# Mamba selective scan block followed by RWKV channel mixing, with layer norms

A Trainium2 kernel in raw Bass, and a series of changes to it. Each change is traced through the code, then its result is given.

The kernel walks 16 chunks of 512 tokens, four to a sequence, and in each chunk runs 16 state columns through a scan whose last values pass to the next chunk of the sequence in `carry`. The scalar engine writes the decay factors with `exps` into three PSUM banks of `da_ps`, the Pool engine multiplies by B in `times_b`, and the vector engine scans. Split columns are scanned in place in PSUM and multiplied by C on the vector engine, while whole columns are scanned into the `hg` ring and multiplied by C on the Pool engine (half of the very last one on the vector engine). Between the columns, stage tables such as `ACT_TURN`, `VEC_TURN` and `PE_TURN` fix at which place each engine handles the projections, norms and channel mixing of neighbouring chunks, in three shared `work` banks. Explicit semaphores with counts computed by functions such as `splits`, `kept_splits` and `use_of` order the engines.

## The inputs

The reference program's inputs, by name, type and shape:

~~~text
L0_attn_x_in: float32 [4, 2048, 256]
L0_attn_W_in: float32 [256, 512]
L0_attn_W_x: float32 [256, 288]
L0_attn_W_dt: float32 [256, 256]
L0_attn_b_dt: float32 [256]
L0_attn_A_log: float32 [256, 16]
L0_attn_D_param: float32 [256]
L0_attn_W_out: float32 [256, 256]
L0_attn_ln_g: float32 [256]
L0_attn_ln_b: float32 [256]
L0_ffn_W_r: float32 [256, 256]
L0_ffn_W_k: float32 [256, 256]
L0_ffn_W_v: float32 [256, 256]
L0_ffn_mu_r: float32 [256]
L0_ffn_mu_k: float32 [256]
~~~

## The kernel

This version passes the check below. Parts that the changes do not touch are left out, as marked.

~~~python
from contextlib import ExitStack
import concourse.bass as bass
from concourse import mybir
P = 128
BATCH, LEN, D = 4, 2048, 256
NS = 16
LC = 512
TB = LC // P
KH = D // P
CPB = LEN // LC
NT = BATCH * CPB
EPS = 1e-5
GN = 4
GROUPS = NS // GN
BG = 2
X_RING = 4
H_RING = 8
DA_BANKS = 3
B_LEAD, C_LAG, Y_LAG = 3, 1, 2
HEAD_COLS = 2
SPLITS = [[0, 2, 5, 6, 8, 11, 12, 14], [0, 2, 3, 5, 6, 8, 11, 12, 14]]
LAST_SPLIT = [0, 5, 6, 11, 12]
F32 = mybir.dt.float32
ALU = mybir.AluOpType
ACT = mybir.ActivationFunctionType
LN_EXP = "natural_log_exp_and_others"
SOFTPLUS = "softplus"
EXP_TANH = "exp_and_others"
ACT_TURN = dict(norm1=3, prev=3, xnT1=4, xnT0=4, hT1=5, bc=6, hT0=7, sp=10, gT0=10, k0=11, z0=11, sum1=15, z1=15,
                sq1=16, tanh=17, ln_exp=20, gT1=20, rs1=21, x0=21, x1=22, sq21=23, sq20=24, rs2=24, k1=26, square=26,
                sum30=26, sum31=27, sum3_set=28, sq3=28, rs3=29, ev0=31, ev1=31, norm3=31)
VEC_TURN = dict(mix1=6, mix0=9, gate=9, z0=12, z1=16, u0=19, u1=22, x21=25, x20=25, v0=31, v1=31)
PE_TURN = dict(hT1=0, xnT1=0, xnT0=0, hT0=1, bc=1, dt0=2, dt1=2, k0=2, z0=3, gT0=3, r0=4, z1=4, r1=4, x0=5, x1=6,
               gT1=6, wo1=7, wo0=7, k1=8, xa1=9, xa0=9, xD=11, v0=11, v1=11, xo0=12, xo1=12)
BANK = dict(k1=0, dt0=1, gT0=1, dt1=0, gT1=2, z1=1, hT1=0, k0=2, r1=2, bc=1, v0=0, xnT0=1, wo1=2, xnT1=2, hT0=2,
            wo0=1, x0=1, x1=0, z0=0, r0=0, v1=1)
ACT_HEAD = dict(xnT0=12, xnT1=20, bc=29, sp=29)
VEC_HEAD = dict(u0=1, small=15, second=18, u1=18, ffn=31)
PE_HEAD = dict(xnT0=3, xnT1=4, bc=5, dt0=10, x0=12, x1=14, ffn=14, dt1=14, z0=15, z1=15)
ACT_TAIL = dict(prev=2, hT1=3, k1=3, hT0=3, gT1=5, gT0=7, tanh=10, sq21=11, sq20=13, rs2=13, k0=14, late_prev=15,
                square=15, sum31=16, sum30=16, sum3_set=17, rs3=18, norm3=18, sq3=18, ev1=18, late_hT0=19,
                late_hT1=19, ev0=22, late_k0=24, late_k1=25, late_square=27, late_tanh=31, late_ev0=31, late_ev1=31)
VEC_TAIL = dict(mix0=2, mix1=3, gate=3, x21=15, x20=15, v1=16, v0=18, late_mix1=20, late_mix0=20, late_v0=30,
                late_v1=30)
PE_TAIL = dict(hT0=0, hT1=0, k1=2, r0=3, gT0=3, gT1=3, r1=3, wo0=4, wo1=4, k0=4, xa0=5, xa1=5, xD=6, v0=6, v1=6,
               xo1=7, late_hT0=8, late_hT1=9, xo0=9, late_r1=10, late_k0=10, late_k1=11, late_r0=11, late_v0=12,
               late_v1=12, late_xo1=15, late_xo0=15)
TAIL_BANK = dict(gT0=0, late_k1=0, late_hT1=1, late_r0=1, late_v0=0, late_k0=0, wo1=2, hT0=2, gT1=1, late_v1=1,
                 late_hT0=0, r0=2, late_r1=2, wo0=1, r1=1, k1=1, v1=1, v0=2, hT1=0, k0=0)
W_BANKS = 3
def made(cols, n):
    return sum(c <= n for c in cols)
def ends(i):
    return (i + 1) % CPB == 0
def runs_of(cols):
    runs = []
    for n in cols:
        if runs and len(runs[-1]) == 1 and runs[-1][0] == n - 1 and n % H_RING:
            runs[-1].append(n)
        else:
            runs.append([n])
    return runs
def need(eng, sem, count):
    if count > 0:
        eng.wait_ge(sem, count)
def mamba_rwkv_layer(nc, x_in, W_in, W_x, W_dt, b_dt, A_log, D_param, W_out, ln_g, ln_b,
                     W_r, W_k, W_v, mu_r, mu_k, out):
    x_v = x_in.rearrange("b (c j p) d -> (b c) p j d", p=P, j=TB)
    out_v = out.rearrange("b (c j p) d -> (b c) p j d", p=P, j=TB)
    bc_dram = nc.dram_tensor("bc_rows_dram", (NT, 2 * NS, LC), F32).ap()
    def halves(w):
        return w.rearrange("(k p) n -> p k n", p=P)
    def column(v):
        return v.rearrange("(k p) -> p k", p=P)
    with ExitStack() as ctx:
        def sb(name, *shape):
            return ctx.enter_context(nc.sbuf_tensor(name, list(shape), F32))
        def ps(name, *shape):
            return ctx.enter_context(nc.psum_tensor(name, list(shape), F32))
        def sem(name):
            return ctx.enter_context(nc.semaphore(name))
# ... lines 82 to 134 left out
        W_LOADS = 9
# ... lines 136 to 148 left out
        START_BANKS = ([y_ps[:, m, :] for m in range(KH)] + [work[W_BANKS - 1][:, :]]
# ... lines 150 to 182 left out
        UNITS = sorted(BANK, key=PE_TURN.get)
        HEAD_UNITS = sorted([unit for unit in BANK if unit in PE_HEAD], key=PE_HEAD.get)
        TAIL_UNITS = sorted(TAIL_BANK, key=PE_TAIL.get)
        MID = [unit for unit in UNITS if unit[:-1] in ("gT", "wo")]
        END = [unit for unit in UNITS if unit[:-1] in ("hT", "r", "k", "v")]
        LATE = ["late_" + unit for unit in END]
        PRE = [unit for unit in UNITS if unit not in MID + END]
        def at_start(t):
            return t == -1
        def at_end(t):
            return t == NT - 1
        def of_step(t, head, turn, tail):
            return head if at_start(t) else tail if at_end(t) else turn
        def bank_of(t, unit):
            return TAIL_BANK[unit] if at_end(t) else BANK[unit]
        def order_of(t):
            return of_step(t, HEAD_UNITS, UNITS, TAIL_UNITS)
        def units_of(t, b):
            on = (PRE if 0 <= t <= NT - 2 else []) + (MID if t >= 1 else []) + (END if t >= 2 else []) + (LATE if at_end(t) else [])
            return [unit for unit in order_of(t) if unit in on and bank_of(t, unit) == b]
        def use_of(t, unit):
            if at_start(t):
                return HEAD_UNITS.index(unit) + 1
            b = bank_of(t, unit)
            return sum(len(units_of(v, b)) for v in range(t)) + units_of(t, b).index(unit) + 1
        def bank(t, unit):
            return START_BANKS[HEAD_UNITS.index(unit) % len(START_BANKS)] if at_start(t) else work[bank_of(t, unit)]
        def ready_sem(t, unit):
            return s["start_ready"] if at_start(t) else work_ready[bank_of(t, unit)]
        def read_sem(t, unit):
            return s["start_read"] if at_start(t) else work_read[bank_of(t, unit)]
        def need_ready(eng, t, unit):
            need(eng, ready_sem(t, unit), use_of(t, unit))
        def need_read(eng, t, unit):
            need(eng, read_sem(t, unit), use_of(t, unit))
        def last_uses(t, units):
            return {0 if at_start(t) else bank_of(t, unit): unit for unit in sorted(units, key=order_of(t).index)}.items()
        def need_all_read(eng, t, units):
            for _, unit in last_uses(t, units):
                need_read(eng, t, unit)
        def need_all_ready(eng, t, units):
            for _, unit in last_uses(t, units):
                need_ready(eng, t, unit)
# ... lines 226 to 233 left out
        def by_block(b):
            return b[:, :].rearrange("p (s d) -> p s d", d=D)
        def by_half(b):
            return b[:, :].rearrange("p (k n) -> p k n", k=KH)
        GT_LAST = K_LAST = [da_ps[:, v, :] for v in range(2)]
        WO_LAST = R_LAST = [da_ps[:, 2, :], work[0][:, :]]
        HT_LAST = [y_ps[:, v, :] for v in range(2)]
        V_LAST = [work[1 + v][:, :] for v in range(2)]
        def v_block(v, b):
            return by_block(V_LAST[v] if v == 0 or b == 0 else HT_LAST[0])[:, b, :]
# ... lines 244 to 247 left out
        def steps(eng, step, close):
# ... lines 249 to 255 left out
            close()
        def column_at(t, par, n, scan, pre, mid):
            if n >= NS:
                return (t + 1, 1 - par, n - NS) if pre else None
            if n < 0:
                return (t - 1, 1 - par, n + NS) if mid else None
            return (t, par, n) if scan else None
        def c_of(n):
            return c_ring[:, n // GN % BG, n % GN:n % GN + 1, :]
        def da_of(n, h):
            return da_ps[:, (KH * n + h) % DA_BANKS, :]
        def da_both(n):
            at = KH * n % DA_BANKS
            return da_ps[:, at:at + KH, :]
        def da_before(n, h):
            at = KH * n + h
            if at >= DA_BANKS:
                return at - DA_BANKS
            return max(m for m in range(KH * NS) if m % DA_BANKS == at) - KH * NS
        def ended(t, end, late):
            return ([("", t - 2)] if end else []) + ([("late_", t - 1)] if late else [])
        LAST = NT - 1
        TOKENS = [slice(0, LC // 2), slice(LC // 2, LC)]
        def split_of(i):
            return LAST_SPLIT if i == LAST else SPLITS[i % 2]
        def whole_of(i):
            return [n for n in range(NS) if n not in split_of(i)]
        def splits(i, n):
            return sum(len(split_of(j)) for j in range(i)) + made(split_of(i), n) if i >= 0 else 0
        def wholes(i, n):
            return sum(len(whole_of(j)) for j in range(i)) + made(whole_of(i), n) if i >= 0 else 0
        def kept_splits(i, n):
            return sum(len(split_of(j)) for j in range(i) if not ends(j)) + made(split_of(i), n) if i >= 0 else 0
        def kept_wholes(i, n):
            return sum(len(whole_of(j)) for j in range(i) if not ends(j)) + made(whole_of(i), n) if i >= 0 else 0
        def column_before(i, n, h):
            at = da_before(n, h) // KH
            return (i, at) if at >= 0 else (i - 1, at + NS)
        @block.sync
        def _(sp):
# ... lines 296 to 309 left out
            def slot_before(i, g):
                return (i, g - BG) if g >= BG else (i - 1, g + BG)
            def load_b(i, g, first=False):
                if first and g == 0:
                    sp.dma_start(b_ring[:, 0, HEAD_COLS:GN, :],
                                 bc_dram[0, HEAD_COLS:GN, :].partition_broadcast(P)).then_inc(b_loaded[0], 16)
                    return
                if not first:
                    before, at = slot_before(i, g)
                    last = GN * at + GN - 1
# ... lines 320 to 322 left out
            def load_c(i, g, first=False):
                if not first:
                    before, at = slot_before(i, g)
                    last = GN * at + GN - 1
                    need(sp, s["g_vec"], splits(before, last))
                    need(sp, s["g_pool"], wholes(before, last))
                sp.dma_start(c_ring[:, g % BG, :, :],
                             bc_dram[i, NS + GN * g:NS + GN * g + GN, :].partition_broadcast(P)).then_inc(c_loaded[g], 16)
            def step(t, par, pre=False, scan=False, mid=False, end=False, late=False, more=False):
                start = t == -1
                if mid:
                    sp.dma_start(xres[:, 1 - par, :, :], x_v[t - 1]).then_inc(s["xres_loaded"], 16)
                if scan:
                    if not (t == 0):
                        load_c(t, 1)
                if more:
                    need(sp, s["xn_done"], t + 2)
                    sp.dma_start(x_tok[:, :, :], x_v[t + 2]).then_inc(s["x_loaded"], 16)
                if scan:
                    load_b(t, 2)
                    load_c(t, 2)
                    load_b(t, 3)
                if pre:
                    need(sp, s["bc_rows_done"], t + 2)
                    sp.dma_start(bc_dram[t + 1], bc_rows[:, :]).then_inc(s["bc_stored"], 16)
                if scan:
                    load_c(t, 3)
                if scan and not late:
                    if mid:
                        for _, unit in last_uses(t, ["wo0", "wo1"]):
                            need_ready(sp, t, unit)
                    sp.dma_start(res[:, :, :], xn_tok[:, par, :, :]).then_inc(s["res_set"], 16)
                if pre:
                    need(sp, s["bc_stored"], 16 * (t + 2))
                    if start:
                        need(sp, s["setup_ev"], 4)
                    load_b(t + 1, 0, start)
                    load_c(t + 1, 0, start)
                    load_b(t + 1, 1, start)
                    if start:
                        load_c(0, 1, True)
                for mark, c in ended(t, end, late):
                    for v in range(2):
                        need_read(sp, t, f"{mark}v{v}")
                    sp.dma_start(out_v[c], r_out[:, :, :]).then_inc(s["out_stored"], 16)
                    if late and c == LAST - 2:
                        sp.dma_start(xres[:, LAST % 2, :, :], x_v[LAST]).then_inc(s["xres_loaded"], 16)
                        need(sp, s["dbx_done"], NS * LAST + GN * (GROUPS - 1))
                        sp.dma_start(w_r_raw, halves(W_r)).then_inc(s["w_r_loaded"], 16)
            def close():
                sp.wait_ge(last_out[0], 1)
                sp.dma_start(out_v[LAST][:, 0:2, :], r_out[:, 0:2, :]).then_inc(s["out_stored"], 16)
                for j in range(2):
                    sp.wait_ge(last_out[1], j + 1)
                    sp.dma_start(out_v[LAST][:, 2 + j, :], r_out[:, 2 + j, :]).then_inc(s["out_stored"], 16)
            steps(sp, step, close)
            sp.wait_ge(s["out_stored"], 16 * (NT + 2))
        @block.gpsimd
        def _(pool):
            pool.memset(ident[:, :], 0.0).then_inc(s["ident0"], 1)
            pool.wait_ge(s["ident0"], 1)
            pool.affine_select(out=ident[:, :], in_=ident[:, :], compare_op=ALU.not_equal, fill=1.0, base=0,
# ... lines 385 to 392 left out
            def times_b(i, ip, n):
# ... lines 394 to 400 left out
                for m in range(KH):
                    need(pool, s[f"u{m}_done"], i + 1)
                need(pool, s["scan_done"], KH * (NS * i + n - X_RING + 1))
                b = b_ring[:, n // GN % BG, n % GN:n % GN + 1, :]
                if i == 0 and n == 0:
# ... lines 406 to 409 left out
            def times_c(i, n):
                need(pool, c_loaded[n // GN], 16 * (i + 1))
                if i == 0 and n == 0:
                    pool.wait_ge(s["w_loaded"], 16 * W_LOADS)
                if ends(i):
                    need(pool, s["scan_done"], KH * (NS * i + n + 1))
                else:
                    need(pool, s["carry_saved"], kept_wholes(i, n))
                part = hg[:, n % H_RING, :, :]
                pool.tensor_tensor(part, part, c_of(n).to_broadcast([P, KH, LC]), ALU.mult).then_inc(s["g_pool"], 1)
            def step(t, par, pre=False, scan=False, mid=False, end=False, late=False, more=False):
                nxt = 1 - par
                for n in range(NS):
                    ahead = column_at(t, par, n + B_LEAD, scan, pre, mid)
                    if ahead:
                        times_b(*ahead)
                    behind = column_at(t, par, n - C_LAG, scan, pre, mid)
                    if behind and behind[2] in whole_of(behind[0]):
                        times_c(behind[0], behind[2])
                    if late and n == NS - 1:
                        for m in range(NS - C_LAG, NS - 1):
                            if m in whole_of(t):
                                times_c(t, m)
            def close():
# ... lines 434 to 436 left out
                pool.wait_ge(c_loaded[GROUPS - 1], 16 * NT)
                pool.wait_ge(s["scan_done"], KH * NS * NT - 1)
                part = hg[:, (NS - 1) % H_RING, 0:1, :]
                pool.tensor_tensor(part, part, c_of(NS - 1), ALU.mult).then_inc(s["g_pool"], 1)
            steps(pool, step, close)
        @block.scalar
        def _(act):
# ... lines 444 to 448 left out
            def norm(dst, src, rs, nm, done):
                for j in range(len(dst)):
                    last = act.activation(dst[j], src[j], ACT.Identity, scale=rs[j], bias=nm[j])
                last.then_inc(done, 1)
            def sums(src, ln, spare):
                for j in range(TB):
                    last = act.activation(spare[:, j, :], src[:, j, :], ACT.Copy, scale=-1.0 / D,
                                          accum_out=nm[ln][:, j:j + 1])
                last.then_inc(ln_sum[ln], 1)
            def squares(src, ln, spare, count):
                need(act, ln_sum[ln], count)
                for j in range(TB):
                    last = act.activation(spare[:, j, :], src[:, j, :], ACT.Square, bias=nm[ln][:, j:j + 1],
                                          accum_out=sq[ln][:, j:j + 1])
                last.then_inc(ln_sq[ln], 1)
            def rsqrt(ln, count, parts=1):
# ... lines 465 to 468 left out
                if ln in nr:
                    need(act, ln_rs[ln], count)
                    for j in range(TB):
                        last = act.activation(nr[ln][:, j:j + 1], nm[ln][:, j:j + 1], ACT.Copy, scale=rs[ln][:, j:j + 1])
                    last.then_inc(ln_nr[ln], 1)
            def first_rsqrt(c):
                act.wait_ge(ln_sq[1], c + 1)
                act.activation(lv[1][:, :], first_mean[c][:, :, 1], ACT.Ln, bias=eps[:, 0:1]).then_inc(ln_lv[1], 1)
                act.wait_ge(ln_lv[1], c + 1)
                act.activation(rs[1][:, :], lv[1][:, :], ACT.Exp, scale=-0.5).then_inc(ln_rs[1], 1)
            def folded_weight(m, dst, src):
                act.wait_ge(s["setup_pe"], m + 1)
                act.activation(dst, src, ACT.Copy).then_inc(s["setup_ev"], 1)
            def blocks_of(a, at=range(TB)):
                return [a[:, j, :] for j in at]
            def scalars_of(a, at=range(TB)):
                return [a[:, j:j + 1] for j in at]
            def read_before(n):
                return sum(unit[0] != "z" for unit in HEAD_UNITS) + sum(unit[0] == "z" for unit in HEAD_UNITS) * (n > NS)
            def exps(i, ip, n, h):
                if i == 0 and n == 0:
                    act.wait_ge(s["start_read"], read_before(NS - 1 + h))
                    act.wait_ge(s["a_set"], 1)
                elif n == 0:
                    need_all_read(act, i - 1, ["dt0", "dt1"])
                j, at = column_before(i, n, h)
                if at in split_of(j):
                    if ends(j):
                        need(act, s["g_vec"], splits(j, at))
                    else:
                        need(act, s["carry_split"], kept_splits(j, at))
                else:
                    need(act, s["scan_done"], KH * NS * i + da_before(n, h) + 1)
                act.activation(da_of(n, h), delta[:, ip, h, :], ACT.Exp,
                               scale=a_neg[:, h, n:n + 1]).then_inc(s["da_ready"], 1)
            def keep_carries(t, run):
                need(act, s["scan_done"], KH * (NS * t + run[-1] + 1))
                slot, k = run[0] % H_RING, len(run)
                act.activation(carry[:, run[0]:run[0] + k, :], hg[:, slot:slot + k, :, LC - 1],
                               ACT.Copy).then_inc(s["carry_saved"], k)
            def step(t, par, pre=False, scan=False, mid=False, end=False, late=False, more=False):
                nxt = 1 - par
                start = t == -1
                def evacuate(v, unit, dst):
                    need_ready(act, v, unit)
                    act.activation(dst, bank(v, unit)[:, :], ACT.Copy).then_inc(read_sem(v, unit), 1)
                def from_pre(unit, dst):
                    evacuate(t, unit, dst)
                def relu_k(m, mark):
                    need_ready(act, t, f"{mark}k{m}")
                    if mark:
                        need_all_ready(act, t, ["v0", "v1"])
                    act.activation(kact[:, m, :], bank(t, f"{mark}k{m}")[:, :],
                                   ACT.Relu).then_inc(read_sem(t, f"{mark}k{m}"), 1)
                def softplus(m):
                    need_ready(act, t, f"dt{m}")
                    act.activation(delta[:, nxt, m, :], bank(t, f"dt{m}")[:, :], ACT.Softplus,
                                   bias=bdt[:, m:m + 1]).then_inc(read_sem(t, f"dt{m}"), 1)
                def scale_x(m):
                    need(act, s["y_added"], NS * (t - 1) + PE_TURN["xD"] - Y_LAG + 1)
                    need_ready(act, t, f"x{m}")
                    need(act, s[f"u{m}_done"], t + 2)
                    act.activation(xT[:, nxt, m, :], bank(t, f"x{m}")[:, :], ACT.Copy,
                                   scale=d_par[:, m:m + 1]).then_inc(read_sem(t, f"x{m}"), 1)
                def first_column(m):
                    act.wait_ge(s["b_turned"], m + 1)
                    act.activation(b_ring[:, 0, m, :], work[1 - m][:, :], ACT.Copy).then_inc(s["b_begun"], 1)
                def hT_in(m, mark, c):
                    b = bank(t, f"{mark}hT{m}")
                    need(act, s["prev_done"], c + 1)
                    need_ready(act, t, f"{mark}hT{m}")
                    act.activation(xk[:, m, 1:LC + 1], b[:, :], ACT.Copy, scale=omk[:, m:m + 1])
                    act.activation(h_of[:, m, 1:LC + 1], b[:, :], ACT.Copy).then_inc(mixed_prev[m], 1)
                def tanh_z(v, m, to):
                    need_ready(act, v, f"z{m}")
                    act.activation(zs[:, to, 2 * m:2 * m + 2, :], by_block(bank(v, f"z{m}")), ACT.Tanh).then_inc(s[f"tanh{m}_done"], 1)
                def tanh_r(mark, c):
                    need(act, s["out_stored"], 16 * c)
                    for v in range(2):
                        need_ready(act, t, f"{mark}r{v}")
                        act.activation(r_out[:, 2 * v:2 * v + 2, :], by_block(bank(t, f"{mark}r{v}")), ACT.Tanh,
                                       scale=0.5).then_inc(read_sem(t, f"{mark}r{v}"), 1)
                def at(stage):
                    return place == of_step(t, ACT_HEAD, ACT_TURN, ACT_TAIL)[stage]
                for place in range(2 * NS):
                    n, half = place // KH, place % KH
                    ahead = column_at(t, par, n + 1, scan, pre, mid)
                    if ahead:
                        exps(*ahead, half)
                    if place == 0 and mid and not ends(t - 1):
                        for run in runs_of(whole_of(t - 1)):
                            if run[-1] == NS - 1:
                                keep_carries(t - 1, run)
                    if scan and not ends(t):
                        for run in runs_of(whole_of(t)):
                            if place == KH * (run[-1] + 1):
                                keep_carries(t, run)
                    if start and place == 0:
                        folded_weight(0, w_inT, by_half(work[0]))
                        folded_weight(1, wxT, by_half(work[1]))
                        act.wait_ge(s["a_loaded"], 48)
                        act.activation(a_exp, a_neg[:, :, :].rearrange("p k n -> p (k n)"), ACT.Exp).then_inc(s["a_exped"], 1)
                        first_rsqrt(0)
                        act.preload_act_table_set(SOFTPLUS)
                        folded_weight(2, w_dtx[:, :, :], by_half(work[0]))
                        folded_weight(3, w_bc[:, :, :], work[2][:, 0:KH * 2 * NS].rearrange("p (k n) -> p k n", k=KH))
                    if t == 0 and place == 0:
                        first_rsqrt(1)
                    if t == 0 and place == 2:
                        act.preload_act_table_set(EXP_TANH)
                        for m in range(2):
                            tanh_z(-1, m, par)
                    if t == 0 and place == 4:
                        act.wait_ge(s["w_loaded"], 16 * W_LOADS)
                        act.wait_ge(s["ident_done"], 1)
                        for k in range(KH):
                            act.activation(b_wide[:, k, :], ident[:, :], ACT.Identity, scale=0.0,
                                           bias=b_col[:, k:k + 1]).then_inc(s["b_set"], 1)
                    if more and not start and at("sum1"):
                        need(act, s["x_loaded"], 16 * (t + 3))
                        sums(x_tok, 1, spare)
                    if more and not start and at("sq1"):
                        squares(x_tok, 1, spare, t + 1)
                    if more and not start and at("rs1"):
                        rsqrt(1, t + 3)
                    if pre and t > 0 and at("norm1"):
                        need(act, ln_nr[1], t)
                        need(act, s["res_set"], 16 * t)
                        norm(blocks_of(xn_tok[:, nxt, :, :]), blocks_of(x_tok), scalars_of(rs[1]),
                             scalars_of(nr[1]), s["xn_done"])
                    for m in range(2):
                        if pre and at(f"xnT{m}"):
                            from_pre(f"xnT{m}", xnT[:, m, :])
                    for mark, c in ended(t, end, late):
                        if at(mark + "prev"):
                            for m in range(KH):
                                need(act, mixed_prev[m], c + 1)
                            if mark:
                                need_all_ready(act, t, ["k0", "k1", "r0", "r1"])
                            act.activation(mixed[:, :, :, 0], mixed[:, :, :, LC], ACT.Copy,
                                           scale=0.0 if c % CPB == 0 else 1.0).then_inc(s["prev_done"], 1)
                        for m in range(2):
                            if at(f"{mark}hT{m}"):
                                hT_in(m, mark, c)
                    if pre and at("bc"):
                        need_ready(act, t, "bc")
                        need(act, s["bc_stored"], 16 * (t + 1))
                        act.activation(bc_rows[:, :], bank(t, "bc")[0:2 * NS, :],
                                       ACT.Copy).then_inc(read_sem(t, "bc"), 1)
                        need_read(act, t, "bc")
                        act.sem_inc(s["bc_rows_done"], 1)
                    if pre and not start and at("sp"):
                        act.preload_act_table_set(SOFTPLUS)
                        for m in range(2):
                            softplus(m)
                        act.preload_act_table_set(EXP_TANH)
                    for mark, c in ended(t, end, late):
                        if at(mark + "tanh"):
                            if late:
                                act.preload_act_table_set(EXP_TANH)
# ... lines 629 to 647 left out
                    for m in range(2):
                        if mid and at(f"gT{m}"):
                            need_ready(act, t, f"gT{m}")
                            act.activation(gated[:, m, :], bank(t, f"gT{m}")[:, :],
                                           ACT.Copy).then_inc(read_sem(t, f"gT{m}"), 1)
                    for v in range(2):
                        if mid and at(f"sq2{v}"):
# ... lines 655 to 681 left out
                    if mid and at("sum3_set"):
                        need_all_read(act, t, ["wo0", "wo1"])
                        act.activation(nm[3][:, :], sum3[:, :], ACT.Copy, scale=-1.0 / D).then_inc(ln_sum[3], 1)
                    if mid and at("sq3"):
                        squares(xres[:, nxt, :, :], 3, h_tok, t)
# ... lines 687 to 692 left out
                    for mark, c in ended(t, end, late):
                        for v in range(2):
                            if at(f"{mark}ev{v}"):
                                need(act, out_ready[v], c + 1)
                                act.activation(r_out[:, 2 * v:2 * v + 2, :], by_block(bank(t, f"{mark}v{v}")),
                                               ACT.Copy).then_inc(read_sem(t, f"{mark}v{v}"), 1)
            def close():
                xr = h_of
                def kept(v):
                    act.wait_ge(last_turned[v], 1)
                    act.activation(gated[:, :, TOKENS[v]], by_half(GT_LAST[v]), ACT.Copy).then_inc(last_kept[v], 1)
                def norm2(v):
                    act.wait_ge(last_wo[v], 1)
# ... lines 706 to 714 left out
                    act.activation(rs[2][:, part], lv[2][:, part], ACT.Exp, scale=-0.5).then_inc(last_rs2[v], 1)
                def norm3(v):
                    part = slice(2 * v, 2 * v + 2)
                    act.wait_ge(last_mean[v], 1)
                    act.activation(lv[3][:, part], mean_var[:, part, 1], ACT.Ln, bias=eps[:, 0:1]).then_inc(last_lv3[v], 1)
                    act.wait_ge(last_lv3[v], 1)
                    act.activation(rs[3][:, part], lv[3][:, part], ACT.Exp, scale=-0.5).then_inc(last_rs3[v], 1)
                def share(v, part, om, mixed_before):
# ... lines 723 to 725 left out
                    for m in range(KH):
                        act.activation(part[:, m, 1 + TOKENS[v].start:1 + TOKENS[v].stop], by_half(HT_LAST[v])[:, m, :],
                                       ACT.Copy, scale=om[:, m:m + 1]).then_inc(last_share[v], 1)
                def relu(v):
                    act.wait_ge(last_k[v], 1)
                    act.activation(kact[:, :, TOKENS[v]], by_half(K_LAST[v]), ACT.Relu).then_inc(last_relu[v], 1)
                    act.wait_ge(last_relu[v], 1)
                    act.activation(kact[:, :, TOKENS[v]], kact[:, :, TOKENS[v]], ACT.Square).then_inc(last_kact[v], 1)
                def tanh(v):
                    act.wait_ge(last_r[v], 1)
                    act.activation(r_out[:, 2 * v:2 * v + 2, :], by_block(R_LAST[v]), ACT.Tanh, scale=0.5).then_inc(last_tanh[v], 1)
                for m in range(KH):
                    act.wait_ge(mixed_prev[m], NT)
                act.activation(xk[:, :, 0], xk[:, :, LC], ACT.Copy).then_inc(s["first_share"], 1)
                for m in range(KH):
                    act.activation(xr[:, m, 0:1], xr[:, m, LC:LC + 1], ACT.Copy, scale=omr[:, m:m + 1]).then_inc(s["first_share"], 1)
                act.wait_ge(s["first_share"], 1 + KH)
                kept(0)
# ... lines 744 to 750 left out
                act.wait_ge(s["w_r_turned"], 1)
                act.activation(w_r_last, w_r_bank, ACT.Copy).then_inc(s["w_r_set"], 1)
                relu(0)
                share(1, xk, omk, 0)
# ... lines 755 to 761 left out
        def _(dve):
# ... lines 763 to 774 left out
            def halve_w_z():
                dve.wait_ge(s["w_z_loaded"], 16)
                dve.tensor_scalar(w_in[:, :, D:], w_in[:, :, D:], 0.5, None, ALU.mult).then_inc(s["w_z_halved"], 1)
            def first_norm(c):
                dve.wait_ge(ln_rs[1], c + 1)
                for j in range(TB):
                    last = dve.tensor_scalar(xn_tok[:, c, j, :], x_tok[:, j, :], first_mean[c][:, j, 0:1], rs[1][:, j:j + 1],
                                             ALU.subtract, ALU.mult)
                last.then_inc(s["xn_done"], 1)
# ... lines 784 to 797 left out
            def small_constants():
                dve.wait_ge(s["a_exped"], 1)
                dve.tensor_scalar(a_neg[:, :, :].rearrange("p k n -> p (k n)"), a_exp, -1.0, None,
                                  ALU.mult).then_inc(s["a_set"], 1)
# ... lines 802 to 812 left out
            def scans(t, n):
                if not t == n == 0:
                    need(dve, s["dbx_done"], NS * t + n + 1)
                first = t % CPB == 0
                if not first and n in split_of(t - 1):
                    need(dve, s["carry_split"], kept_splits(t - 1, n))
                elif not first:
                    need(dve, s["carry_saved"], kept_wholes(t - 1, n))
                need(dve, s["y_added"], NS * t + n - H_RING + 1)
                for h in range(KH):
                    if t == n == 0:
                        need(dve, s["dbx_done" if h else "dbx_begun"], 1)
                    need(dve, s["da_ready"], KH * (NS * t + n) + h + 1)
                    out = da_of(n, h) if n in split_of(t) else hg[:, n % H_RING, h, :]
                    dve.tensor_tensor_scan(out, da_of(n, h), dbx[:, n % X_RING, h, :],
                                           0.0 if first else carry[:, n, h:h + 1], ALU.mult, ALU.add).then_inc(s["scan_done"], 1)
            def times_c(t, n):
                need(dve, c_loaded[n // GN], 16 * (t + 1))
                need(dve, s["scan_done"], KH * (NS * t + n + 1))
                dve.tensor_tensor(hg[:, n % H_RING, :, :], da_both(n), c_of(n).to_broadcast([P, KH, LC]),
                                  ALU.mult).then_inc(s["g_vec"], 1)
                if not ends(t):
                    dve.tensor_copy(carry[:, n, :], da_both(n)[:, :, LC - 1]).then_inc(s["carry_split"], 1)
            def step(t, par, pre=False, scan=False, mid=False, end=False, late=False, more=False):
                nxt = 1 - par
                start = t == -1
                def affine(v):
                    b = by_block(bank(t, f"wo{v}"))
                    need(dve, ln_rs[2], t)
                    for j in range(2):
                        at_j = 2 * v + j
                        last = dve.scalar_tensor_tensor(b[:, j, :], b[:, j, :], rs[2][:, at_j:at_j + 1], g_all[:, :],
                                                        ALU.mult, ALU.mult)
                    last.then_inc(ln2_g[v], 1)
                def times_x(m):
                    need_read(dve, t, f"dt{m}")
                    need_ready(dve, t, f"x{m}")
                    dve.tensor_tensor(u[:, nxt, m, :], bank(t, f"x{m}")[:, :], delta[:, nxt, m, :],
                                      ALU.mult).then_inc(s[f"u{m}_done"], 1)
                def silu(v, m, to):
                    need_ready(dve, v, f"z{m}")
                    need(dve, s[f"tanh{m}_done"], v + 2)
                    part = zs[:, to, 2 * m:2 * m + 2, :]
                    dve.scalar_tensor_tensor(part, part, 1.0, by_block(bank(v, f"z{m}")), ALU.add,
                                             ALU.mult).then_inc(read_sem(v, f"z{m}"), 1)
# ... lines 858 to 863 left out
                def out_of(v, mark):
                    b = by_block(bank(t, f"{mark}v{v}"))
                    part = r_out[:, 2 * v:2 * v + 2, :]
                    need_read(dve, t, f"{mark}r{v}")
                    need_ready(dve, t, f"{mark}v{v}")
                    dve.scalar_tensor_tensor(b, part, 1.0, b, ALU.add, ALU.mult).then_inc(s[f"gv{v}_done"], 1)
                def at(stage):
                    return place == of_step(t, VEC_HEAD, VEC_TURN, VEC_TAIL)[stage]
                for place in range(2 * NS):
                    n, after = place // 2, place % 2
                    if scan and not after:
                        scans(t, n)
                    if scan and after and n in split_of(t):
                        times_c(t, n)
                    if start and place == 0:
                        first_moments(0)
                        first_norm(0)
                        halve_w_z()
                    if start and at("second"):
                        first_moments(1)
                    if start and at("ffn"):
# ... lines 885 to 914 left out
            def close():
                par = LAST % 2
                def gate(v):
                    part = slice(2 * v, 2 * v + 2)
                    dve.tensor_tensor(gated_tok[:, part, :], y_tok[:, part, :], zs[:, par, part, :],
                                      ALU.mult).then_inc(last_gated[v], 1)
                def affine_last(v):
# ... lines 922 to 927 left out
                    last.then_inc(last_g[v], 1)
                def second(v):
                    b = by_block(WO_LAST[v])
                    part = xres[:, par, 2 * v:2 * v + 2, :]
# ... lines 932 to 964 left out
                dve.wait_ge(c_loaded[GROUPS - 1], 16 * NT)
                dve.wait_ge(s["scan_done"], KH * NS * NT)
                part = hg[:, (NS - 1) % H_RING, 1:2, :]
                dve.tensor_tensor(part, part, c_of(NS - 1), ALU.mult).then_inc(s["g_last"], 1)
# ... lines 969 to 990 left out
        def _(pe):
# ... lines 992 to 1047 left out
            def project(out, w, x, cols):
                for k in range(KH):
                    last = pe.matmul(out, w[:, k, cols], x[:, k, :], start=k == 0, stop=k == KH - 1)
                return last
# ... lines 1052 to 1068 left out
            def turned(bank, src, k):
                for j in range(TB):
                    last = pe.transpose(bank[:, j * P:(j + 1) * P], src[:, j, k * P:(k + 1) * P], ident[:, :])
                return last
            def keep_busy(bank, n):
                for _ in range(n):
                    pe.matmul(bank[:, :], ident[:, :], w_in[:, 0, :], start=True, stop=True)
            def step(t, par, pre=False, scan=False, mid=False, end=False, late=False, more=False):
                nxt = 1 - par
                i = t + 1
# ... lines 1079 to 1191 left out
            def close():
# ... lines 1193 to 1198 left out
                def gated_turned(v):
                    pe.wait_ge(last_gated[v], 1)
                    turn_half(GT_LAST[v], gated_tok, v).then_inc(last_turned[v], 1)
                def residual(v):
                    for b in range(2):
                        pe.matmul(by_block(WO_LAST[v])[:, b, :], ident[:, :], xn_tok[:, LAST % 2, 2 * v + b, :], start=b == 0,
                                  stop=False, skip_group_check=True)
                def wo(v):
                    pe.wait_ge(last_kept[v], 1)
                    by_token(WO_LAST[v], v, gated, w_out, True).then_inc(last_wo[v], 1)
                def h_turned(v):
                    pe.wait_ge(last_norm[v], 1)
                    turn_half(HT_LAST[v], h_tok, v).then_inc(last_hT[v], 1)
                def k_of(v):
                    pe.wait_ge(last_mix[v], 1)
                    for m in range(KH):
                        last = project(by_half(K_LAST[v])[:, m, :], w_kT, xk[:, :, TOKENS[v]], slice(m * P, (m + 1) * P))
                    last.then_inc(last_k[v], 1)
                def r_of(v):
                    pe.wait_ge(last_mix[v], 2)
                    by_token(R_LAST[v], v, h_of[:, :, 0:LC], w_r_last).then_inc(last_r[v], 1)
                def v_of(v):
                    pe.wait_ge(last_kact[v], 1)
                    for b in range(2):
# ... lines 1223 to 1226 left out
                        if v == 1 or b == 1:
                            last.then_inc(last_v[v], 1)
                pe.wait_ge(s["scan_done"], KH * (NS * NT - 1))
                need(pe, s["g_vec"], splits(LAST, NS - 1))
                residual(0)
# ... lines 1232 to 1257 left out
_INS = ["L0_attn_x_in", "L0_attn_W_in", "L0_attn_W_x", "L0_attn_W_dt", "L0_attn_b_dt", "L0_attn_A_log",
        "L0_attn_D_param", "L0_attn_W_out", "L0_attn_ln_g", "L0_attn_ln_b", "L0_ffn_W_r", "L0_ffn_W_k",
        "L0_ffn_W_v", "L0_ffn_mu_r", "L0_ffn_mu_k"]
_OUT = ((BATCH, LEN, D), "float32")
def kernel(**inputs):
# ... lines 1263 to 1268 left out
    for name in _INS:
        a = _np.ascontiguousarray(inputs[name])
        arrays[f"in_{name}_dram"] = a
        args.append(nc.dram_tensor(f"in_{name}_dram", a.shape, _mybir.dt.from_np(a.dtype), kind="ExternalInput").ap())
    shape, dtype = _OUT
    args.append(nc.dram_tensor("out_0_dram", shape, _mybir.dt.from_np(_np.dtype(dtype)), kind="ExternalOutput").ap())
# ... lines 1275 to 1278 left out
~~~

## The check

Each version is built for the chip and then run in the instruction-level simulator with its race detector on. The run must end, and the outputs must be finite and agree with the reference within bounds. A version can fail by a data race (a PSUM bank conflict among them), a semaphore race, a deadlock, NaN or inf, wrong values, a read of memory that it has not written, or a refusal by the build. The simulator fills memory that was never written with NaN and refuses most reads of bytes that still belong to an earlier tile.

## Change 1, to the kernel above

~~~diff
--- before.py
+++ after.py
@@ -506,6 +506,9 @@
                 slot, k = run[0] % H_RING, len(run)
                 act.activation(carry[:, run[0]:run[0] + k, :], hg[:, slot:slot + k, :, LC - 1],
                                ACT.Copy).then_inc(s["carry_saved"], k)
+            def keep_split_carry(t, n):
+                need(act, s["g_vec"], splits(t, n))
+                act.activation(carry[:, n, :], da_both(n)[:, :, LC - 1], ACT.Copy).then_inc(s["carry_split"], 1)
             def step(t, par, pre=False, scan=False, mid=False, end=False, late=False, more=False):
                 nxt = 1 - par
                 start = t == -1
@@ -553,6 +556,8 @@
                 for place in range(2 * NS):
                     n, half = place // KH, place % KH
                     ahead = column_at(t, par, n + 1, scan, pre, mid)
+                    if half and scan and not ends(t) and n in split_of(t):
+                        keep_split_carry(t, n)
                     if ahead:
                         exps(*ahead, half)
                     if place == 0 and mid and not ends(t - 1):
@@ -831,8 +836,6 @@
                 need(dve, s["scan_done"], KH * (NS * t + n + 1))
                 dve.tensor_tensor(hg[:, n % H_RING, :, :], da_both(n), c_of(n).to_broadcast([P, KH, LC]),
                                   ALU.mult).then_inc(s["g_vec"], 1)
-                if not ends(t):
-                    dve.tensor_copy(carry[:, n, :], da_both(n)[:, :, LC - 1]).then_inc(s["carry_split"], 1)
             def step(t, par, pre=False, scan=False, mid=False, end=False, late=False, more=False):
                 nxt = 1 - par
                 start = t == -1
~~~

The change moves the copy of a split column's last `da_both(n)` element into `carry` from the vector engine's `times_c` to a scalar-engine function, `keep_split_carry`, which waits on `g_vec`. Two things are to be checked: whether `keep_split_carry` reads `da_both(n)` before any `exps` call overwrites those banks, and whether every wait on `carry_split` is met by an increment that can be issued before it.

`da_both(n)` covers banks 2n and 2n + 1 modulo `DA_BANKS` = 3. At place 2n, `exps` of column n + 1 writes bank 2n + 2, the third one. At place 2n + 1 `keep_split_carry(t, n)` stands directly before `exps` of column n + 1 with h = 1, which writes bank 2n + 3, that is bank 2n. For that call `da_before` is 2n, so it waits on `carry_split` at `kept_splits(t, n)`, raised when the copy completes. The wait on `g_vec` at `splits(t, n)` puts the vector engine's own read first. The copy lies between both.

The test `not ends(t) and n in split_of(t)` admits exactly the columns that `kept_splits` counts, one increment each. `exps` waits for increments issued earlier on its own queue. `scans(t + 1, n)` waits for place 2n + 1 of step t, and the same call needs `da_ready` from `exps` issued later still. In the kernel above, `exps` waited at this same point for the vector copy that followed the `g_vec` multiply, so the new wait asks for less. No circle arises.

Verdict: it passes the check.

Result: the version passed the check.

## Change 2, to the kernel above

This one passes the check and is taken as given; some later changes start from it.

~~~diff
--- before.py
+++ after.py
@@ -26,27 +26,27 @@
 LN_EXP = "natural_log_exp_and_others"
 SOFTPLUS = "softplus"
 EXP_TANH = "exp_and_others"
-ACT_TURN = dict(norm1=3, prev=3, xnT1=4, xnT0=4, hT1=5, bc=6, hT0=7, sp=10, gT0=10, k0=11, z0=11, sum1=15, z1=15,
-                sq1=16, tanh=17, ln_exp=20, gT1=20, rs1=21, x0=21, x1=22, sq21=23, sq20=24, rs2=24, k1=26, square=26,
+ACT_TURN = dict(prev=0, norm1=3, xnT1=4, xnT0=4, hT1=5, bc=6, hT0=7, sp=10, k0=11, z0=11, sum1=12, gT0=13, z1=14,
+                sq1=15, gT1=18, tanh=19, ln_exp=20, rs1=21, x0=21, x1=22, sq21=23, sq20=23, rs2=23, k1=24, square=25,
                 sum30=26, sum31=27, sum3_set=28, sq3=28, rs3=29, ev0=31, ev1=31, norm3=31)
-VEC_TURN = dict(mix1=6, mix0=9, gate=9, z0=12, z1=16, u0=19, u1=22, x21=25, x20=25, v0=31, v1=31)
-PE_TURN = dict(hT1=0, xnT1=0, xnT0=0, hT0=1, bc=1, dt0=2, dt1=2, k0=2, z0=3, gT0=3, r0=4, z1=4, r1=4, x0=5, x1=6,
-               gT1=6, wo1=7, wo0=7, k1=8, xa1=9, xa0=9, xD=11, v0=11, v1=11, xo0=12, xo1=12)
-BANK = dict(k1=0, dt0=1, gT0=1, dt1=0, gT1=2, z1=1, hT1=0, k0=2, r1=2, bc=1, v0=0, xnT0=1, wo1=2, xnT1=2, hT0=2,
-            wo0=1, x0=1, x1=0, z0=0, r0=0, v1=1)
-ACT_HEAD = dict(xnT0=12, xnT1=20, bc=29, sp=29)
-VEC_HEAD = dict(u0=1, small=15, second=18, u1=18, ffn=31)
-PE_HEAD = dict(xnT0=3, xnT1=4, bc=5, dt0=10, x0=12, x1=14, ffn=14, dt1=14, z0=15, z1=15)
-ACT_TAIL = dict(prev=2, hT1=3, k1=3, hT0=3, gT1=5, gT0=7, tanh=10, sq21=11, sq20=13, rs2=13, k0=14, late_prev=15,
-                square=15, sum31=16, sum30=16, sum3_set=17, rs3=18, norm3=18, sq3=18, ev1=18, late_hT0=19,
-                late_hT1=19, ev0=22, late_k0=24, late_k1=25, late_square=27, late_tanh=31, late_ev0=31, late_ev1=31)
-VEC_TAIL = dict(mix0=2, mix1=3, gate=3, x21=15, x20=15, v1=16, v0=18, late_mix1=20, late_mix0=20, late_v0=30,
-                late_v1=30)
-PE_TAIL = dict(hT0=0, hT1=0, k1=2, r0=3, gT0=3, gT1=3, r1=3, wo0=4, wo1=4, k0=4, xa0=5, xa1=5, xD=6, v0=6, v1=6,
-               xo1=7, late_hT0=8, late_hT1=9, xo0=9, late_r1=10, late_k0=10, late_k1=11, late_r0=11, late_v0=12,
-               late_v1=12, late_xo1=15, late_xo0=15)
-TAIL_BANK = dict(gT0=0, late_k1=0, late_hT1=1, late_r0=1, late_v0=0, late_k0=0, wo1=2, hT0=2, gT1=1, late_v1=1,
-                 late_hT0=0, r0=2, late_r1=2, wo0=1, r1=1, k1=1, v1=1, v0=2, hT1=0, k0=0)
+VEC_TURN = dict(mix1=6, mix0=8, gate=8, z0=12, z1=16, u0=20, u1=22, x21=25, x20=25, v0=31, v1=31)
+PE_TURN = dict(hT0=0, hT1=1, xnT1=1, xnT0=1, bc=1, dt0=2, dt1=2, k0=2, z0=4, z1=5, gT0=5, r0=6, r1=6, gT1=6, x1=7,
+               x0=7, wo1=7, wo0=7, k1=7, xa1=9, xa0=9, v0=12, v1=12, xo0=12, xo1=12, xD=14)
+BANK = dict(x0=1, r0=0, xnT0=1, v0=2, dt1=1, x1=0, wo0=2, dt0=0, z1=1, k0=2, r1=2, z0=0, gT1=1, xnT1=0, hT1=1, hT0=2,
+            wo1=1, v1=0, gT0=2, k1=0, bc=0)
+ACT_HEAD = dict(xnT0=17, bc=19, xnT1=19, sp=25)
+VEC_HEAD = dict(small=5, second=7, u0=16, u1=22, ffn=25)
+PE_HEAD = dict(xnT0=1, xnT1=3, bc=4, dt0=5, x1=9, x0=9, dt1=9, ffn=12, z0=13, z1=15)
+ACT_TAIL = dict(prev=0, hT1=3, hT0=3, gT0=6, tanh=9, gT1=10, sq20=11, k1=11, sq21=13, rs2=13, k0=14, late_prev=15,
+                square=15, sum31=17, sum30=17, sum3_set=17, rs3=17, norm3=17, sq3=17, ev1=18, late_hT0=19,
+                late_hT1=19, late_k1=22, ev0=24, late_k0=24, late_square=24, late_tanh=31, late_ev0=31, late_ev1=31)
+VEC_TAIL = dict(mix1=4, gate=4, mix0=4, x21=15, x20=15, v1=18, v0=19, late_mix0=20, late_mix1=21, late_v0=29,
+                late_v1=29)
+PE_TAIL = dict(hT0=0, hT1=0, r0=2, gT0=2, gT1=2, r1=2, wo0=4, wo1=4, k0=4, k1=4, xD=6, xa0=6, xa1=6, xo1=7, v0=7,
+               v1=7, late_hT0=8, late_hT1=9, xo0=9, late_k1=11, late_r0=11, late_k0=11, late_r1=12, late_v1=12,
+               late_v0=13, late_xo1=15, late_xo0=15)
+TAIL_BANK = dict(late_hT1=0, r1=0, k1=1, v1=0, hT1=0, v0=1, gT0=2, late_v0=0, late_k1=0, late_r1=1, late_k0=2, hT0=1,
+                 r0=1, late_v1=2, wo0=2, wo1=0, late_r0=0, gT1=2, k0=1, late_hT0=2)
 W_BANKS = 3
 def made(cols, n):
     return sum(c <= n for c in cols)
~~~

## Change 3, on top of change 1

~~~diff
--- before.py
+++ after.py
@@ -556,8 +556,6 @@
                 for place in range(2 * NS):
                     n, half = place // KH, place % KH
                     ahead = column_at(t, par, n + 1, scan, pre, mid)
-                    if half and scan and not ends(t) and n in split_of(t):
-                        keep_split_carry(t, n)
                     if ahead:
                         exps(*ahead, half)
                     if place == 0 and mid and not ends(t - 1):
~~~

The change removes from the scalar engine's place loop the two lines that call `keep_split_carry` for split columns. Two things are to be checked: whether `carry_split` receives the increments that `exps` and `scans` wait for, and whether `carry[:, n, :]` of each split column is written before the next chunk's scan reads it.

In the version it starts from, `times_c` no longer raises `carry_split`, and the two removed lines held the call of `keep_split_carry`. Its waiters stay. In step 0, `exps` of column 1 with h = 0 waits for nothing, since `splits(-1, 14)` is 0, and brings `da_ready` to 3. At place 1, `exps` of column 1 with h = 1 has `da_before` = 3 - 3 = 0, so `column_before` gives column 0 of chunk 0. That column is in `split_of(0)` and `ends(0)` is false, so the scalar engine waits on `carry_split` at `kept_splits(0, 0)` = 1, while the count is 0.

The vector engine finishes both scans of column 0, its `times_c` and the first scan of column 1, then needs `da_ready` 4 from the blocked `exps`. `scan_done` stays at 3, and `times_b` of column 5 needs 2 * (5 - 4 + 1) = 4. Nothing that remains raises `carry_split`.

`carry[:, n, :]` of a split column has lost its writer too, but its reader in chunk 1 lies behind this stop. The kernel hangs in step 0.

Verdict: it deadlocks.

Result: the version deadlocked.

~~~text
DeadlockException: Deadlock detected!
simulate(): machine quiescent with 15 timeline(s) still parked — deadlock:
  Core 0: ACT is stuck at I-2300 (Activation, kernel.py:502): carry_split (Sem131) is 0 and must be >= 1. Nothing found on this core adds to it.
  Core 0: PL is stuck at I-618 (TensorTensor, kernel.py:408): scan_done (Sem129) is 3 and must be >= 4. DVE I-5563
~~~

## Change 4, on top of change 1

~~~diff
--- before.py
+++ after.py
@@ -18,35 +18,30 @@
 DA_BANKS = 3
 B_LEAD, C_LAG, Y_LAG = 3, 1, 2
 HEAD_COLS = 2
-SPLITS = [[0, 2, 5, 6, 8, 11, 12, 14], [0, 2, 3, 5, 6, 8, 11, 12, 14]]
-LAST_SPLIT = [0, 5, 6, 11, 12]
+SPLITS = [[3, 5, 6, 8, 11, 12, 14], [3, 5, 6, 8, 11, 12, 14]]
+LAST_SPLIT = [2, 3, 5, 6, 8, 14]
 F32 = mybir.dt.float32
 ALU = mybir.AluOpType
 ACT = mybir.ActivationFunctionType
 LN_EXP = "natural_log_exp_and_others"
 SOFTPLUS = "softplus"
 EXP_TANH = "exp_and_others"
-ACT_TURN = dict(norm1=3, prev=3, xnT1=4, xnT0=4, hT1=5, bc=6, hT0=7, sp=10, gT0=10, k0=11, z0=11, sum1=15, z1=15,
-                sq1=16, tanh=17, ln_exp=20, gT1=20, rs1=21, x0=21, x1=22, sq21=23, sq20=24, rs2=24, k1=26, square=26,
-                sum30=26, sum31=27, sum3_set=28, sq3=28, rs3=29, ev0=31, ev1=31, norm3=31)
-VEC_TURN = dict(mix1=6, mix0=9, gate=9, z0=12, z1=16, u0=19, u1=22, x21=25, x20=25, v0=31, v1=31)
-PE_TURN = dict(hT1=0, xnT1=0, xnT0=0, hT0=1, bc=1, dt0=2, dt1=2, k0=2, z0=3, gT0=3, r0=4, z1=4, r1=4, x0=5, x1=6,
-               gT1=6, wo1=7, wo0=7, k1=8, xa1=9, xa0=9, xD=11, v0=11, v1=11, xo0=12, xo1=12)
-BANK = dict(k1=0, dt0=1, gT0=1, dt1=0, gT1=2, z1=1, hT1=0, k0=2, r1=2, bc=1, v0=0, xnT0=1, wo1=2, xnT1=2, hT0=2,
-            wo0=1, x0=1, x1=0, z0=0, r0=0, v1=1)
-ACT_HEAD = dict(xnT0=12, xnT1=20, bc=29, sp=29)
-VEC_HEAD = dict(u0=1, small=15, second=18, u1=18, ffn=31)
-PE_HEAD = dict(xnT0=3, xnT1=4, bc=5, dt0=10, x0=12, x1=14, ffn=14, dt1=14, z0=15, z1=15)
-ACT_TAIL = dict(prev=2, hT1=3, k1=3, hT0=3, gT1=5, gT0=7, tanh=10, sq21=11, sq20=13, rs2=13, k0=14, late_prev=15,
-                square=15, sum31=16, sum30=16, sum3_set=17, rs3=18, norm3=18, sq3=18, ev1=18, late_hT0=19,
-                late_hT1=19, ev0=22, late_k0=24, late_k1=25, late_square=27, late_tanh=31, late_ev0=31, late_ev1=31)
-VEC_TAIL = dict(mix0=2, mix1=3, gate=3, x21=15, x20=15, v1=16, v0=18, late_mix1=20, late_mix0=20, late_v0=30,
-                late_v1=30)
-PE_TAIL = dict(hT0=0, hT1=0, k1=2, r0=3, gT0=3, gT1=3, r1=3, wo0=4, wo1=4, k0=4, xa0=5, xa1=5, xD=6, v0=6, v1=6,
-               xo1=7, late_hT0=8, late_hT1=9, xo0=9, late_r1=10, late_k0=10, late_k1=11, late_r0=11, late_v0=12,
-               late_v1=12, late_xo1=15, late_xo0=15)
-TAIL_BANK = dict(gT0=0, late_k1=0, late_hT1=1, late_r0=1, late_v0=0, late_k0=0, wo1=2, hT0=2, gT1=1, late_v1=1,
-                 late_hT0=0, r0=2, late_r1=2, wo0=1, r1=1, k1=1, v1=1, v0=2, hT1=0, k0=0)
+ACT_TURN = dict(norm1=0, xnT0=2, xnT1=2, prev=2, hT0=4, hT1=6, sp=10, tanh=12, sum1=12, bc=8, k0=12, gT0=14, gT1=14, z0=16, z1=16, ln_exp=18, sq1=18, sq21=18, sq20=18, k1=20, rs2=20, rs1=22, sum30=22, sum31=22, x0=18, square=24, sum3_set=24, sq3=26, x1=20, rs3=28, norm3=28, ev0=28, ev1=30)
+VEC_TURN = dict(mix0=7, mix1=7, gate=7, u0=17, x20=21, x21=21, u1=19, z0=19, z1=19, v0=27, v1=29)
+PE_TURN = dict(hT0=0, xnT0=0, xnT1=0, dt0=1, dt1=2, hT1=2, r1=3, r0=3, k0=4, bc=3, gT0=4, gT1=4, k1=5, x0=7, x1=8,
+               wo1=5, wo0=5, xa0=7, xa1=7, z1=7, z0=7, v0=11, v1=11, xo0=14, xo1=15, xD=14)
+BANK = dict(v1=2, hT1=0, x0=0, hT0=2, wo1=2, x1=1, z0=2, dt0=1, gT1=0, bc=0, gT0=1, xnT0=1, wo0=0, k0=2, k1=1, z1=0,
+            r0=2, v0=0, dt1=1, r1=0, xnT1=0)
+ACT_HEAD = dict(xnT0=0, xnT1=0, bc=2, sp=4)
+VEC_HEAD = dict(small=1, u0=3, u1=3, second=5, ffn=7)
+PE_HEAD = dict(xnT0=0, xnT1=0, bc=1, dt0=2, x0=3, dt1=4, x1=5, z0=6, z1=6, ffn=7)
+ACT_TAIL = dict(prev=0, hT0=2, hT1=2, tanh=6, gT0=8, gT1=8, sq20=10, k1=12, sq21=12, rs2=12, late_prev=14, k0=14, square=14, sum30=14, sum31=16, sum3_set=16, sq3=16, rs3=16, norm3=16, ev0=16, late_hT0=18, late_hT1=18, ev1=20, late_k0=22, late_k1=24, late_square=24, late_tanh=28, late_ev0=30, late_ev1=30)
+VEC_TAIL = dict(mix0=3, mix1=3, gate=7, x20=13, x21=13, v0=15, v1=15, late_mix0=19, late_mix1=19, late_v0=29, late_v1=29)
+PE_TAIL = dict(hT0=0, hT1=0, r0=1, r1=1, gT0=2, gT1=2, k1=2, wo0=3, wo1=3, k0=5, xa0=5, xa1=5, v0=6, v1=6, xo0=7,
+               late_hT0=10, late_hT1=10, xD=10, xo1=10, late_k0=11, late_k1=11, late_r0=12, late_r1=12, late_v0=14,
+               late_v1=14, late_xo0=14, late_xo1=15)
+TAIL_BANK = dict(late_k0=1, late_r0=0, hT0=2, k0=0, r1=2, v0=1, k1=0, late_k1=2, hT1=1, late_v0=0, v1=0, late_hT0=1,
+                 wo0=1, r0=0, late_hT1=2, late_v1=2, gT0=1, wo1=2, gT1=2, late_r1=1)
 W_BANKS = 3
 def made(cols, n):
     return sum(c <= n for c in cols)
@@ -362,8 +357,7 @@
                     if start:
                         load_c(0, 1, True)
                 for mark, c in ended(t, end, late):
-                    for v in range(2):
-                        need_read(sp, t, f"{mark}v{v}")
+                    need_read(sp, t, mark + "v1")
                     sp.dma_start(out_v[c], r_out[:, :, :]).then_inc(s["out_stored"], 16)
                     if late and c == LAST - 2:
                         sp.dma_start(xres[:, LAST % 2, :, :], x_v[LAST]).then_inc(s["xres_loaded"], 16)
~~~

The change replaces the split-column lists, stage tables and bank maps, and makes the output DMA wait for the read of `v1` alone. Two things are to be checked: whether `bc` can become ready before the scalar engine waits for it, with `dt0` and `dt1` sharing a bank, and whether both halves of `r_out` are written once the read of `v1` is counted.

In step 0 only the `PRE` units are on. Sorted by `PE_TURN`, they begin `xnT0=0`, `xnT1=0`, `dt0=1`, `dt1=2`, `bc=3`. `BANK` puts `xnT0`, `dt0` and `dt1` on bank 1, as uses 1, 2 and 3, and `xnT1` and `bc` on bank 0, as uses 1 and 2. Before `dt1` overwrites bank 1, use 2 must be read, so `work_read[1]` has to be 2. The read of `dt0` is counted only by `softplus(0)`, at stage `sp=10` on the scalar engine.

That engine meets `bc=8` first. `need_ready(act, t, "bc")` asks `work_ready[0]` for 2, and the count is 1, from `xnT1`. The tensor engine issues `bc` after `dt1`, where it stands with `work_read[1]` at 1. So `bc` waits for `dt1`, `dt1` for `softplus(0)`, and `softplus(0)` for the scalar engine to pass `bc`. The circle is closed.

For `r_out`, `ev0` is issued ahead of `ev1` in the steady, tail and late stages. `units_of` turns those units on from step 2, which is never reached.

Verdict: it deadlocks.

Result: the version deadlocked.

~~~text
DeadlockException: Deadlock detected!
simulate(): machine quiescent with 7 timeline(s) still parked — deadlock:
  Core 0: ACT waits for PE, PE waits for ACT.
  Core 0: ACT is stuck at I-2384 (EventSemaphore, just before kernel.py:615): work_ready0 (Sem232) is 1 and must be >= 2. PE I-8498 (Matmult, kernel.py:1047) would add 1, but comes 13 instructions after I-8483, where PE is stuck; 131 more instructions would add to it.
  Core 0: PE is stuck at I-8483 (EventSemaphore, just before kernel.py:1047): work_read1 (Sem236) is 1 and must be >= 2. ACT I-2396 (Activation, kernel.py:522) would add 1, but comes 7 instructions after I-2384, where ACT is stuck; 92 more instructions would add to it.
[cut]
~~~

## Change 5, on top of change 2

~~~diff
--- before.py
+++ after.py
@@ -506,6 +506,9 @@
                 slot, k = run[0] % H_RING, len(run)
                 act.activation(carry[:, run[0]:run[0] + k, :], hg[:, slot:slot + k, :, LC - 1],
                                ACT.Copy).then_inc(s["carry_saved"], k)
+            def keep_split_carry(t, n):
+                need(act, s["g_vec"], splits(t, n))
+                act.activation(carry[:, n, :], da_both(n)[:, :, LC - 1], ACT.Copy).then_inc(s["carry_split"], 1)
             def step(t, par, pre=False, scan=False, mid=False, end=False, late=False, more=False):
                 nxt = 1 - par
                 start = t == -1
@@ -553,6 +556,8 @@
                 for place in range(2 * NS):
                     n, half = place // KH, place % KH
                     ahead = column_at(t, par, n + 1, scan, pre, mid)
+                    if half and scan and not ends(t) and n in split_of(t):
+                        keep_split_carry(t, n)
                     if ahead:
                         exps(*ahead, half)
                     if place == 0 and mid and not ends(t - 1):
~~~

The change adds `keep_split_carry` to the scalar engine and calls it for each kept split column, leaving the vector engine's `times_c` as it stands. Two things are to be checked: whether the increments of `carry_split` agree with the counts from `kept_splits`, and whether all accesses to `carry[:, n, :]` and `da_both(n)` by the two engines are ordered against each other and against `exps`.

For each split column of a kept chunk, `times_c` still issues its `tensor_copy` with one increment of `carry_split`, and `keep_split_carry` adds a second. Chunk 0 has 8 split columns, so it gives 16 increments where `kept_splits` counts 8. A wait in `exps` can then be met by one copy while the other is still reading. The first such wait, `exps` of column 1 with h = 1, stands behind the scalar copy of column 0 on its queue.

That copy is where the order breaks first. The vector engine issues the multiply of `da_both(0)`, which raises `g_vec` to 1, and then the `tensor_copy` that reads `da_both(0)` again. The scalar engine waits only for `g_vec` at `splits(0, 0)` = 1. That covers the multiply but not the `tensor_copy` after it. Both copies then read the same two banks of `da_ps` on 128 partitions, and both write `carry[:, 0, :]`, with no semaphore between them. The Trainium skill's PSUM page counts two engines reading one bank and quadrant together as a collision that can return wrong data.

Verdict: it fails with a data race.

Result: the version failed with a data race.

~~~text
PsumBankConflict: PSUM bank conflict (core 0): Activation READ(da_ps) and the earlier DVE READ(da_ps) both use PSUM bank 2, partitions 0-31, and nothing orders them: the earlier instruction is DVE instruction #43 and engine Activation is only synchronized with DVE instructions through #42. Two engines may not access one 2048-byte PSUM bank within the same 32-partition quadrant at the same time, reads included and whether or not their bytes overlap (here partitions 0-127 on DVE and 0-127 on Activation): the bank is one single-ported RAM per partition and the hardware does not arbitrate. On trn2 the NEFF runs to completion and NRT reports TRAINIUM_NC_ERROR_TYPE_PSUM_COLLISION (NRT_EXEC_COMPLETED_WITH_ERR, code 1004), a colliding read can return corrupted data and a colliding Activation or DVE write is mostly dropped; measured for every pairing of a PE write, an Activation read or write and a DVE read or write in one block, clean across quadrants and across banks. Order the two with a semaphore wait, or put them on different banks. (neuron-cc's scheduler fences such pairs, in a pass concourse does not run; Tile serializes the accesses to each PSUM bank.)
[cut]
~~~

## Change 6, to the kernel above

~~~diff
--- before.py
+++ after.py
@@ -578,7 +578,7 @@
                         act.preload_act_table_set(EXP_TANH)
                         for m in range(2):
                             tanh_z(-1, m, par)
-                    if t == 0 and place == 4:
+                    if t == 0 and n == 2:
                         act.wait_ge(s["w_loaded"], 16 * W_LOADS)
                         act.wait_ge(s["ident_done"], 1)
                         for k in range(KH):
~~~

The change replaces the condition `place == 4` with `n == 2` on the block that fills `b_wide` on the scalar engine at `t == 0`. Two things are to be checked: whether the increments of `b_set` agree with the counts that its waiters use, and whether every write to `b_wide` is ordered before the reads that depend on it.

`n` is `place // KH` with `KH` = 2, so `n == 2` holds at places 4 and 5, and the block runs twice. Each pass issues two activations with one increment of `b_set` each, four in all where `place == 4` gave two. Counts 1 and 2 come from the first pass, as its writes complete, so the surplus leaves no wait for such a count unmet.

For the writes, the pass at place 5 stores `b_wide[:, 0, :]` again. Between the two passes the scalar engine waits for the `xnT` units, and in `exps` of column 3 with h = 1 on `carry_split` at `kept_splits(0, 2)` = 2. The latter covers scalar work up to `exps` of column 2, issued at places 2 and 3. `w_loaded` and `ident_done` were met before the first pass. No line there waits on `b_set`, the semaphore these writes raise, so the second write is not ordered after completion of the first. Both passes store the same values, so a chip would hold the same bytes; the check's race rule is what is broken.

Verdict: it fails with a data race.

Result: the version failed with a data race.

~~~text
RaceCondition: Single-core race (core 0)
WRITE(b_wide) without proper synchronization with prior op WRITE(b_wide) which is Activation instruction #32, but this WRITE is only synchronized with Activation instructions through #29.
Prior Instruction I-2316 : ACT Activation wait:S[ident_done]>=1 out=[dt.float32@b_wide_set:[[256, 128], [1, 128]]] in=[dt.float32@ident_set:[[128, 128], [1, 128]], dt.float32@b_col_set:[[2, 128], [1, 1]], 0, 0] func=ActivationFunctionType.Identity  update:S[b_set]++1
Current Instruction I-2326 : ACT Activation wait:S[ident_done]>=1 out=[dt.float32@b_wide_set:[[256, 128], [1, 128]]] in=[dt.float32@ident_set:[[128, 128], [1, 128]], dt.float32@b_col_set:[[2, 128], [1, 1]], 0, 0] func=ActivationFunctionType.Identity  update:S[b_set]++1
~~~

## Change 7, on top of change 2

~~~diff
--- before.py
+++ after.py
@@ -506,6 +506,9 @@
                 slot, k = run[0] % H_RING, len(run)
                 act.activation(carry[:, run[0]:run[0] + k, :], hg[:, slot:slot + k, :, LC - 1],
                                ACT.Copy).then_inc(s["carry_saved"], k)
+            def keep_split_carry(t, n):
+                need(act, s["g_vec"], splits(t, n))
+                act.activation(carry[:, n, :], da_both(n)[:, :, LC - 1], ACT.Copy).then_inc(s["carry_split"], 1)
             def step(t, par, pre=False, scan=False, mid=False, end=False, late=False, more=False):
                 nxt = 1 - par
                 start = t == -1
@@ -553,6 +556,8 @@
                 for place in range(2 * NS):
                     n, half = place // KH, place % KH
                     ahead = column_at(t, par, n + 1, scan, pre, mid)
+                    if half and scan and not ends(t) and n in split_of(t):
+                        keep_split_carry(t, n)
                     if ahead:
                         exps(*ahead, half)
                     if place == 0 and mid and not ends(t - 1):
@@ -831,8 +836,6 @@
                 need(dve, s["scan_done"], KH * (NS * t + n + 1))
                 dve.tensor_tensor(hg[:, n % H_RING, :, :], da_both(n), c_of(n).to_broadcast([P, KH, LC]),
                                   ALU.mult).then_inc(s["g_vec"], 1)
-                if not ends(t):
-                    dve.tensor_copy(carry[:, n, :], da_both(n)[:, :, LC - 1]).then_inc(s["carry_split"], 1)
             def step(t, par, pre=False, scan=False, mid=False, end=False, late=False, more=False):
                 nxt = 1 - par
                 start = t == -1
~~~

The change moves the copy of a split column's carry from the vector engine's `times_c` to `keep_split_carry` on the scalar engine, under the replaced stage tables. Two things are to be checked: whether the vector engine can reach `times_c(t, n)` without a scalar-engine stage placed after `keep_split_carry(t, n)`, and whether `keep_split_carry` reads `da_both(n)` before `exps` overwrites those banks.

The vector engine issues `times_c(t, n)` at place 2n + 1, after `scans(t, n)`, whose `da_ready` counts come from `exps` at places 2n - 2 and 2n - 1. In the version it starts from, `exps` of column n + 1 with h = 1 stood at this same point of the scalar queue and waited on `carry_split` for the vector copy that followed the multiply. The new wait on `g_vec` asks for one vector instruction less, with the scalar engine stopped at the same spot, so no later stage becomes necessary. `scans(t + 1, n)` now waits for the scalar copy, but also needs `exps` issued after it. `ends(-1)` and `ends(15)` are true, so the head and tail tables meet no call.

For column 5, `da_both` covers banks 1 and 2. `exps` of column 6 writes bank 0 at place 10. At place 11 the copy precedes the write of bank 1, whose `da_before` is 10, column 5, so it waits for the copy's own `carry_split` count. The next scan in bank 1 needs that write's `da_ready`. Both accesses follow the copy. Bank 2 is written by `exps` of column 7 at place 12, whose `da_before` is 11, column 5 again, so the same wait holds.

Verdict: it passes the check.

Result: the version passed the check.
